# A change to a kernel

A Trainium2 kernel in raw Bass. Each change is traced through the code before it is run; then its result is given, and at the end why.

## The inputs

From the reference program:

~~~python
kernel_name = 'mk_vit_tower_postln_d1_tok_img1024_r4_6b3ebd'
~~~

The reference program's inputs, by name, type and shape:

~~~text
x: float32 [16, 3, 96, 96]
L0_tok_W_lin: float32 [256, 768]
L0_tok_b_lin: float32 [256]
L0_tok_class_token: float32 [1, 1, 256]
L0_tok_position_embeddings: float32 [1, 37, 256]
L0_attn_Wq: float32 [256, 1024]
L0_attn_Wk: float32 [256, 1024]
L0_attn_Wv: float32 [256, 512]
L0_attn_Wa: float32 [256, 8]
L0_attn_Wb: float32 [256, 8]
L0_attn_Wg: float32 [256, 512]
L0_attn_Wo: float32 [512, 256]
L0_attn_A_log: float32 [8]
L0_attn_dt_bias: float32 [8]
L0_attn_conv_q: float32 [1024, 4]
L0_attn_conv_k: float32 [1024, 4]
L0_attn_conv_v: float32 [512, 4]
L0_attn_o_norm_w: float32 [64]
L0_ffn_weight_q: int8 [256, 256]
L0_ffn_weight_scale: float32 [256]
L0_ffn_bias: float32 [256]
~~~

## The kernel

This version passes the check below. Parts that the changes do not touch are left out, as marked.

~~~python
from contextlib import ExitStack
import numpy as np
import concourse.bass as bass
from concourse import mybir
F32 = mybir.dt.float32
BF16 = mybir.dt.bfloat16
I8 = mybir.dt.int8
I32 = mybir.dt.int32
ALU = mybir.AluOpType
ACT = mybir.ActivationFunctionType
AX = mybir.AxisListType
P = 128
NSEQ, T, TP = 16, 37, 40
NT = NSEQ * TP
SPT = 3
TT = SPT * TP
NTILE = -(-NSEQ // SPT)
NTP = NTILE * TT
D = 256
DC = D // P
NF = 6
NPATCH = T - 1
H, KD, VD = 8, 128, 64
NPAIR = H // 2
KS = 4
BL = 10
NB = TP // BL
HSEQ = NSEQ // 2
HTOK = HSEQ * T
HALF = SPT * TT
EPS_NORM2 = 1e-12
EPS_RMS = 1e-5
EPS_LN = 1e-5
EPS_Q = 1e-6
MAGIC = 12582912.0
NR = (BL - 1) * (BL - 1)
TRI = 2 * BL
C_ID = 0
C_IDB = C_ID + P
C_ME = C_IDB + NT
C_MD = C_ME + NT
C_BO = C_MD + NT
C_LOC = C_BO + TT
C_TI = C_LOC + BL
C_END = C_TI + 2 * NTILE * BL
PART = 32
KPART = 2 * PART + H
def tiles_of(half):
    return [(n, min(TT, NT - n * TT), (n - half * SPT) * TT) for n in range(half * SPT, (half + 1) * SPT)]
ZEROED = 1 + 2 * 5 + 2 + 4 + 4
def first(pair):
    return isinstance(pair, int) and pair == 0
def rows_of(n):
    return min(TT, NT - n * TT)
def vit_layer(nc, xT, wlin, wq, wk, wv, wg, wab, wo, pos, vecs, taps, adt, onw, consts, sels, wffn, fvec, out):
    with ExitStack() as ctx:
        def sb(name, shape, dt=F32):
            return ctx.enter_context(nc.sbuf_tensor(name, shape, dt))
        def bank(name, dt=F32):
            return ctx.enter_context(nc.psum_tensor(name, [P, 2048 // mybir.dt.size(dt)], dt))
        def sem(name):
            return ctx.enter_context(nc.semaphore(name))
# ... lines 63 to 75 left out
        wo_sb = sb("wo_sb", [P, NPAIR, D])
        wf8 = sb("wf8", [P, DC * D // 4], I32)
        wf = sb("wf", [P, DC, D], BF16)
        fv_sb = sb("fv_sb", [TT, 2, D])
        idb16 = sb("idb16", [P, P], BF16)
        hT = sb("hT", [P, DC, NTP])
# ... lines 82 to 95 left out
        XPW = KS - 1 + NT
# ... lines 97 to 109 left out
        mhalf_c = sb("mhalf_c", [TT, 2 * NTILE])
# ... lines 111 to 114 left out
        EM = [EMs[:, h, :, :] for h in range(2)]
# ... lines 116 to 124 left out
        ZP = [ZPs[:, h, :, :, :] for h in range(2)]
        R = sb("R", [TT, NTILE, 2, VD])
# ... lines 127 to 133 left out
        OT = sb("OT", [P, NPAIR * NT])
# ... lines 135 to 139 left out
        h1, h1b = [tiles_in(x_sb[:, :, :].rearrange("p f n -> p (f n)"), j) for j in range(2)]
        hr = tiles_in(wlin_sb[:, :, :].rearrange("p f n -> p (f n)"))
        x2 = tiles_in(EMs[:, :, :, :].rearrange("p h m t -> p (h m t)"))
        res = sb("res", [TT, NTILE, D])
        f2 = tiles_in(ZPs[:, :, :, :, :].rearrange("p h n m t -> p (h n m t)"))
        st1 = sb("st1", [TT, NTILE, 6])
        mv1 = sb("mv1", [TT, NTILE, 2])
        rs1 = sb("rs1", [TT, NTILE])
        amax = sb("amax", [TT, NTILE])
        qs = sb("qs", [TT, NTILE])
        rqs = sb("rqs", [TT, NTILE])
        hq = sb("hq", [TT, NTILE, D], BF16)
        hqT = sb("hqT", [P, NTILE, DC, TT], BF16)
        st2 = sb("st2", [TT, NTILE, 6])
        mv2 = sb("mv2", [TT, NTILE, 2])
        ve = sb("ve", [TT, 2, NTILE])
        rs2 = sb("rs2", [TT, NTILE])
        nm1 = sb("nm1", [TT, NTILE])
        nmr = sb("nmr", [TT, NTILE])
        hello = sb("hello", [P, 1])
        ident = cst[:, C_ID:C_ID + P]
# ... lines 161 to 167 left out
        PA = [bank("PA0"), bank("PA1")]
        PS = [bank("PS0"), bank("PS1")]
        PR = ctx.enter_context(nc.psum_tensor("PR", [P, 2, 512], F32))
        PRF = PR[:, :, :].rearrange("p b n -> p (b n)")
        PQ = NTILE * NR
        PYV = ctx.enter_context(nc.psum_tensor("PYV", [P, 2, 512], F32))
        PY = [PYV[:, 0, :], PYV[:, 1, :]]
        PX = [PA[0], PA[1], PS[0], PS[1]]
        PSB = [PR[:, n, :].bitcast(BF16) for n in range(2)]
# ... lines 177 to 184 left out
        zeroed = sem("zeroed")
# ... lines 186 to 218 left out
        zp_copied = sem("zp_copied")
# ... lines 220 to 222 left out
        gate_silu = sem("gate_silu")
        osq_done = sem("osq_done")
        o_step = sem("o_step")
        og_made = sem("og_made")
# ... lines 227 to 229 left out
        ot_copied = sem("ot_copied")
        wo_ready = sem("wo_ready")
        ln1_step = sem("ln1_step")
        h1_made = sem("h1_made")
        q_step = sem("q_step")
        hr_made = sem("hr_made")
        hqT_made = sem("hqT_made")
        ffn_step = sem("ffn_step")
        ln2_step = sem("ln2_step")
        rs1_made = sem("rs1_made")
        h1b_made = sem("h1b_made")
        rs2_made = sem("rs2_made")
        nmr_made = sem("nmr_made")
        nm1_made = sem("nm1_made")
        hq_made = sem("hq_made")
        res_made = sem("res_made")
        x1_done = sem("x1_done")
        qT_done = sem("qT_done")
        ffn_done = sem("ffn_done")
        stored = sem("stored")
# ... lines 250 to 252 left out
        def _(sp):
            for j in range(NF):
                sp.dma_start(x_sb[:, j, :], xT[j]).then_inc(patch_loaded[j], 16)
                sp.dma_start(wlin_sb[:, j, :], wlin[j]).then_inc(patch_loaded[j], 16)
            sp.dma_start(cst[:, :], consts).then_inc(cst_loaded, 16)
            sp.dma_start(wg_sb[:, :], wg).then_inc(wg_loaded, 16)
            with sp.Fori(1, NPAIR) as q:
                sp.wait_ge(proj_done, q * 10 - 10 + 4)
                sp.dma_start(wk_sb[:, :, :], wk[bass.ds(q, 1)].rearrange("a p c n -> (a p) c n")).then_inc(wk_loaded, 16)
                sp.wait_ge(proj_done, q * 10 - 10 + 8)
                sp.dma_start(wq_sb[:, :, :], wq[bass.ds(q, 1)].rearrange("a p c n -> (a p) c n")).then_inc(wq_loaded, 16)
                sp.wait_ge(proj_done, q * 10)
                sp.dma_start(wv_sb[:, :, :], wv[bass.ds(q, 1)].rearrange("a p c n -> (a p) c n")).then_inc(wv_loaded, 16)
            for n in range(NTILE):
                r = rows_of(n)
                sp.wait_ge(res_made, n + 1)
                sp.dma_start(out[n * TT:n * TT + r, :], res[0:r, n, :]).then_inc(stored, 16)
            sp.wait_ge(stored, 16 * NTILE)
        @block.gpsimd
        def _(gp):
            gp.memset(hT[:, :, :], 0.0).then_inc(zeroed, 1)
            for c in range(5):
                gp.memset(xp[c][:, :], 0.0).then_inc(zeroed, 1)
                gp.memset(kqv[c][:, NT:], 0.0).then_inc(zeroed, 1)
            for h in range(2):
                gp.memset(qsq[h][:, NT:], 0.0).then_inc(zeroed, 1)
            for h in range(2):
                gp.memset(Xd[h][:, NT:], 0.0).then_inc(zeroed, 1)
                gp.memset(EM[h][:, :, NT:], 0.0).then_inc(zeroed, 1)
            gp.memset(half_c[:, :], 0.5).then_inc(zeroed, 1)
            gp.memset(mhalf_c[:, :], -0.5).then_inc(zeroed, 1)
            gp.memset(ones[:, :], 1.0).then_inc(zeroed, 1)
            gp.memset(parts[:, :], 0.0).then_inc(zeroed, 1)
            gp.wait_ge(cst_loaded, 16)
            gp.wait_ge(zeroed, ZEROED)
            def off_diagonal(h, v):
                gp.wait_ge(scores_read, v * 8 + 2 * h + 2)
                gp.tensor_tensor(EM[h][:, 0, 0:NT], Xf[h][:, :], mask_e, ALU.mult).then_inc(et_made, 1)
            def k_norm(v):
                gp.wait_ge(blk_step, v * 6 + 3)
                gp.tensor_tensor(kn[:, :], n2[:, :], half_c[:, :], ALU.pow).then_inc(kn_made, 1)
            def o_scale(h, u):
                gp.wait_ge(o_step, u * 4 + 2 * h + 2)
                gp.tensor_tensor(onrm[h][:, :], omean[h][:, :], mhalf_c[:, 0:NTILE], ALU.pow).then_inc(onrm_made, 1)
                gp.wait_ge(onrm_made, u * 2 + h + 1)
                gp.wait_ge(og_made, u * 2 + h + 1)
                gp.tensor_tensor(ogn[:, :, h, :], og[h][:, :, :],
                                 onrm[h][:, :].unsqueeze(2).broadcast_to([TT, NTILE, VD]),
                                 ALU.mult).then_inc(ogn_made, 1)
            def body(u, v):
                if v is not None:
                    off_diagonal(0, v)
                    off_diagonal(1, v)
                    k_norm(v)
                if u is not None:
                    o_scale(0, u)
                    o_scale(1, u)
            body(None, 0)
            with gp.Fori(0, NPAIR - 1) as p:
                body(p, p + 1)
            body(NPAIR - 1, None)
            gp.wait_ge(tail_loaded, 16 * 4)
            for n in range(NTILE + 2):
                if n < NTILE:
                    r = rows_of(n)
                    gp.wait_ge(ln1_step, 3 * n + 3)
                    gp.tensor_tensor(rs1[0:r, n:n + 1], ve[0:r, 0, n:n + 1], mhalf_c[0:r, 0:1], ALU.pow).then_inc(rs1_made, 1)
                if 1 <= n <= NTILE:
                    m = n - 1
                    r = rows_of(m)
                    gp.wait_ge(h1_made, m + 1)
                    gp.tensor_tensor(h1b[0:r, m, :], h1[0:r, m, :], fv_sb[0:r, 1, :], ALU.add).then_inc(h1b_made, 1)
                if n >= 2:
                    m = n - 2
                    r = rows_of(m)
                    gp.wait_ge(ln2_step, 3 * m + 3)
                    gp.tensor_tensor(rs2[0:r, m:m + 1], ve[0:r, 1, m:m + 1], mhalf_c[0:r, 0:1], ALU.pow).then_inc(rs2_made, 1)
        @block.scalar
        def _(act):
# ... lines 332 to 344 left out
            def copy_xp(c, half, w):
                act.wait_ge(proj_done, w * 10 + 2 * c + half + 1)
                if not first(w):
                    act.wait_ge(conv_tap[c], w * 3)
                dst = xp[c][:, KS - 1:XPW].rearrange("p (n t) -> p n t", t=TP)
                act.activation(dst[:, half * HSEQ:(half + 1) * HSEQ, 0:T],
                               PA[half][:, 0:HTOK].rearrange("p (n t) -> p n t", t=T),
                               ACT.Copy).then_inc(xp_copied, 1)
            def tap0(c, w):
                act.wait_ge(xp_copied, w * 10 + 2 * c + 2)
                if not first(w):
                    act.wait_ge(silu_done[c], w)
                act.activation(conv[c][:, 0:NT], xp[c][:, 0:NT], ACT.Copy,
                               scale=tap_sb[:, bass.ds(w * (5 * KS) + c * KS, 1)]).then_inc(conv0_made[c], 1)
            def silu(c, w):
                act.wait_ge(conv_tap[c], w * 3 + 3)
                if not first(w):
                    if c < 4:
                        act.wait_ge(scores_done, w * 8 - 2 + 2 * (c % 2))
                    else:
                        act.wait_ge(vtrans_done, w * 2)
                act.activation(kqv[c][:, 0:NT], conv[c][:, 0:NT], ACT.Silu).then_inc(silu_done[c], 1)
# ... lines 367 to 371 left out
            def gate_half(half, u):
                act.wait_ge(gate_done, u * 2 + half + 1)
                act.activation(gate[:, half * SPT:(half + 1) * SPT, :],
                               PA[half][0:TT, 0:SPT * 2 * VD].rearrange("p (n v) -> p n v", v=2 * VD),
                               ACT.Silu).then_inc(gate_silu, 1)
            def copy_zp(h, j, u):
                act.wait_ge(zp_done, u * 6 + 3 * h + j + 1)
                act.activation(ZP[h][:, 2 * j:2 * j + 2, :, :].rearrange("p n m t -> p (n m t)"),
                               PS[(3 * h + j) % 2][0:TT, 0:4 * TT], ACT.Copy).then_inc(zp_copied, 1)
            def square_o(h, u):
                act.wait_ge(solve_done, u * 8 + 6 + h + 1)
                act.activation(osq[h][:, :, :].rearrange("p n v -> p (n v)"), PY[h][0:TT, 0:NTILE * VD],
                               ACT.Square).then_inc(osq_done, 1)
            def copy_ot(half, u):
                act.wait_ge(otrans_done, u * 2 + half + 1)
                n = HALF if half == 0 else NT - HALF
                act.activation(OT[:, bass.ds(u * NT + half * HALF, n)], PA[half][:, 0:n],
                               ACT.Copy).then_inc(ot_copied, 1)
            act.wait_ge(small_loaded, 16 * 5)
            act.activation(expA[:, :], adt_sb[:, 0:1], ACT.Exp).then_inc(alpha_act, 1)
            act.wait_ge(zeroed, ZEROED)
            copy_xp(0, 0, 0)
            copy_xp(0, 1, 0)
# ... lines 395 to 421 left out
            def body(u, v, w):
                U, V, W = u is not None, v is not None, w is not None
                if W: copy_xp(0, 0, w)
                if U: copy_zp(0, 0, u)
                if U: copy_zp(0, 1, u)
                if W: copy_xp(0, 1, w)
                if U: copy_zp(0, 2, u)
                if U: copy_zp(1, 0, u)
                if V: silu(2, v)
                if U: copy_zp(1, 1, u)
                if U: copy_zp(1, 2, u)
                if V: square_q(0, v)
                if W: tap0(0, w)
                if V: silu(3, v)
                if W: copy_xp(1, 0, w)
                if V: square_q(1, v)
                if W: copy_xp(1, 1, w)
                if V: silu(4, v)
                if W: tap0(1, w)
                if W: copy_xp(2, 0, w)
                if W: copy_xp(2, 1, w)
                if W: tap0(2, w)
                if U: square_o(0, u)
                if U: square_o(1, u)
                if U: gate_half(0, u)
                if U: gate_half(1, u)
                if W: silu(0, w)
                if W: copy_xp(3, 0, w)
                if W: copy_xp(3, 1, w)
                if W: tap0(3, w)
                if W: silu(1, w)
                if W: copy_xp(4, 0, w)
                if W: copy_xp(4, 1, w)
                if U: copy_ot(0, u)
                if U: copy_ot(1, u)
                if W: tap0(4, w)
# ... lines 458 to 461 left out
            body(NPAIR - 1, None, None)
            for n in range(NTILE + 3):
                if n < NTILE:
                    r = rows_of(n)
                    act.wait_ge(ln1_step, 3 * n + 3)
                    act.wait_ge(nm1_made, n + 1)
                    act.activation(h1[0:r, n, :], PX[n % 4][0:r, 0:D], ACT.Identity, bias=nm1[0:r, n:n + 1],
                                   scale=rs1[0:r, n:n + 1]).then_inc(h1_made, 1)
                if 1 <= n <= NTILE:
                    m = n - 1
                    r = rows_of(m)
                    act.wait_ge(q_step, 3 * m + 3)
                    act.activation(hr[0:r, m, :], h1[0:r, m, :], ACT.Copy, bias=MAGIC, scale=rqs[0:r, m:m + 1]).then_inc(hr_made, 1)
                    act.wait_ge(hr_made, m + 1)
                    act.activation(hq[0:r, m, :], hr[0:r, m, :], ACT.Copy, bias=-MAGIC).then_inc(hq_made, 1)
                if n >= 3:
                    m = n - 3
                    r = rows_of(m)
                    act.wait_ge(nmr_made, m + 1)
                    act.activation(res[0:r, m, :], x2[0:r, m, :], ACT.Identity, bias=nmr[0:r, m:m + 1],
                                   scale=rs2[0:r, m:m + 1]).then_inc(res_made, 1)
        @block.vector
        def _(dve):
            dve.wait_ge(small_loaded, 16 * 5)
            for m in range(DC):
                dve.tensor_scalar(posb[:, m, :], pos_sb[:, m, 1:T], vec_sb[:, 0, m:m + 1], None, ALU.add).then_inc(h_step, 1)
            dve.tensor_tensor(clsp[:, :], vec_sb[:, 1, :], pos_sb[:, :, 0], ALU.add).then_inc(h_step, 1)
            dve.wait_ge(zeroed, ZEROED)
            dve.wait_ge(h_step, 3)
            hv = hT[:, :, 0:NT].rearrange("p c (n t) -> p c n t", t=TP)
# ... lines 492 to 634 left out
            def y_round(h, j, u):
                dve.wait_ge(solve_done, u * 8 + 2 * j + h + 1)
                dve.tensor_tensor(y[h][:, :, :], R[:, :, h, :],
                                  PY[h][0:TT, 0:NTILE * VD].rearrange("p (n v) -> p n v", v=VD),
                                  ALU.subtract).then_inc(y_made, 1)
            def o_gate(h, u):
                dve.wait_ge(osq_done, u * 2 + h + 1)
                dve.wait_ge(gate_silu, u * 2 + 2)
                dve.tensor_tensor(og[h][:, :, :], PY[h][0:TT, 0:NTILE * VD].rearrange("p (n v) -> p n v", v=VD),
                                  gate[:, :, h * VD:(h + 1) * VD], ALU.mult).then_inc(og_made, 1)
# ... lines 645 to 652 left out
            def body(u, v, w):
                U, V, W = u is not None, v is not None, w is not None
# ... lines 655 to 705 left out
            body(NPAIR - 2, NPAIR - 1, None)
            dve.wait_ge(tail_loaded, 16 * 4)
            dve.tensor_scalar(wo_sb[:, :, :], wo_sb[:, :, :], onw_sb[:, 0:1], None, ALU.mult).then_inc(wo_ready, 1)
            dve.tensor_copy(wf[:, :, :].rearrange("p c n -> p (c n)"), wf8[:, :].bitcast(I8)).then_inc(wo_ready, 1)
            dve.tensor_copy(idb16[:, :], ident).then_inc(wo_ready, 1)
            body(NPAIR - 1, None, None)
            def stats(n):
                r = rows_of(n)
                dve.wait_ge(x1_done, n + 1)
                dve.bn_stats(st1[0:r, n, :], PX[n % 4][0:r, 0:D]).then_inc(ln1_step, 1)
                dve.wait_ge(ln1_step, 3 * n + 1)
                dve.bn_aggr(mv1[0:r, n, :], st1[0:r, n, :]).then_inc(ln1_step, 1)
                dve.wait_ge(ln1_step, 3 * n + 2)
                dve.tensor_scalar(ve[0:r, 0, n:n + 1], mv1[0:r, n, 1:2], EPS_LN, None, ALU.add).then_inc(ln1_step, 1)
            def centre(n, mv, rs, nm, made, done):
                r = rows_of(n)
                dve.wait_ge(made, n + 1)
                dve.scalar_tensor_tensor(nm[0:r, n:n + 1], mv[0:r, n, 0:1], -1.0, rs[0:r, n:n + 1],
                                         ALU.mult, ALU.mult).then_inc(done, 1)
            def q_scale(n):
                r = rows_of(n)
                dve.wait_ge(h1_made, n + 1)
                dve.tensor_reduce(amax[0:r, n:n + 1], h1[0:r, n, :], AX.X, ALU.max, apply_absolute_value=True).then_inc(q_step, 1)
                dve.wait_ge(q_step, 3 * n + 1)
                dve.tensor_scalar(qs[0:r, n:n + 1], amax[0:r, n:n + 1], EPS_Q, 1.0 / 127.0, ALU.max, ALU.mult).then_inc(q_step, 1)
                dve.wait_ge(q_step, 3 * n + 2)
                dve.reciprocal(rqs[0:r, n:n + 1], qs[0:r, n:n + 1]).then_inc(q_step, 1)
            def clip(n):
                r = rows_of(n)
                dve.wait_ge(qT_done, n + 1)
                dve.tensor_scalar(hqT[:, n, :, 0:r], PSB[n % 2][:, 0:DC * TT].rearrange("p (c t) -> p c t", c=DC)[:, :, 0:r],
                                  -128.0, 127.0, ALU.max, ALU.min).then_inc(hqT_made, 1)
            def ln2(n):
                r = rows_of(n)
                dve.wait_ge(ffn_done, n + 1)
                dve.scalar_tensor_tensor(f2[0:r, n, :], PY[n % 2][0:r, 0:D], qs[0:r, n:n + 1], fv_sb[0:r, 0, :],
                                         ALU.mult, ALU.mult).then_inc(ffn_step, 1)
                dve.wait_ge(ffn_step, 2 * n + 1)
                dve.wait_ge(h1b_made, n + 1)
                dve.tensor_tensor(x2[0:r, n, :], f2[0:r, n, :], h1b[0:r, n, :], ALU.add).then_inc(ffn_step, 1)
                dve.wait_ge(ffn_step, 2 * n + 2)
                dve.bn_stats(st2[0:r, n, :], x2[0:r, n, :]).then_inc(ln2_step, 1)
                dve.wait_ge(ln2_step, 3 * n + 1)
                dve.bn_aggr(mv2[0:r, n, :], st2[0:r, n, :]).then_inc(ln2_step, 1)
                dve.wait_ge(ln2_step, 3 * n + 2)
                dve.tensor_scalar(ve[0:r, 1, n:n + 1], mv2[0:r, n, 1:2], EPS_LN, None, ALU.add).then_inc(ln2_step, 1)
            for n in range(NTILE + 4):
                if n < NTILE:
                    stats(n)
                if 1 <= n <= NTILE:
                    centre(n - 1, mv1, rs1, nm1, rs1_made, nm1_made)
                if 2 <= n <= NTILE + 1:
                    clip(n - 2)
                if 1 <= n <= NTILE:
                    q_scale(n - 1)
                if 2 <= n <= NTILE + 1:
                    ln2(n - 2)
                if 3 <= n <= NTILE + 2:
                    centre(n - 3, mv2, rs2, nmr, rs2_made, nmr_made)
        @block.tensor
        def _(pe):
            for j in range(NF):
                pe.wait_ge(patch_loaded[j], 32)
                for m in range(DC):
                    for half in range(2):
                        n = HSEQ * NPATCH
                        mm = pe.matmul((PA, PS)[m][half][:, 0:n], wlin_sb[:, j, m * P:(m + 1) * P],
                                       x_sb[:, j, half * n:(half + 1) * n], start=(j == 0), stop=(j == NF - 1))
            mm.then_inc(patch_done, 1)
            w_of = ((wk_sb, 0), (wk_sb, 1), (wq_sb, 0), (wq_sb, 1), (wv_sb, 0))
            landed = (wk_loaded, wk_loaded, wq_loaded, wq_loaded, wv_loaded)
            read = [None, None]
            def take(half, sem, value):
                if read[half] is not None:
                    pe.wait_ge(*read[half])
                read[half] = (sem, value)
            def project(c, half, w):
                if half == 0:
                    pe.wait_ge(landed[c], w * 16 + 16)
                wt, h = w_of[c]
                take(half, xp_copied, w * 10 + 2 * c + half + 1)
                for k in range(DC):
                    mm = pe.matmul(PA[half][:, 0:HTOK], wt[:, k, h * KD:(h + 1) * KD],
                                   hT[:, k, 0:NT].rearrange("p (n t) -> p n t", t=TP)[:, half * HSEQ:(half + 1) * HSEQ, 0:T],
                                   start=(k == 0), stop=(k == DC - 1))
                mm.then_inc(proj_done, 1)
            def gates(half, u):
                take(half, gate_silu, u * 2 + half + 1)
                for i, (n, _, _) in enumerate(tiles_of(half)):
                    for k in range(DC):
                        mm = pe.matmul(PA[half][0:TT, i * 2 * VD:(i + 1) * 2 * VD], hT[:, k, n * TT:(n + 1) * TT],
                                       wg_sb[:, bass.ds((u * DC + k) * (2 * VD), 2 * VD)], start=(k == 0), stop=(k == DC - 1))
                mm.then_inc(gate_done, 1)
# ... lines 799 to 842 left out
            def scores(k, v, u):
                q, h, half = k // 4, (k // 2) % 2, k % 2
                if k >= 2:
                    pe.wait_ge(scores_read, v * 8 + k - 1)
                elif u is not None:
                    pe.wait_ge(zp_copied, u * 6 + 5 + k)
                if half == 0:
                    pe.wait_ge(silu_done[2 * q + h], v + 1)
                    if q:
                        pe.wait_ge(silu_done[h], v + 1)
                for n, cols, off in tiles_of(half):
                    mm = pe.matmul(PS[k % 2][0:TT, off:off + cols], kT[h][:, n * TT:(n + 1) * TT],
                                   (kT, qT)[q][h][:, n * TT:n * TT + cols], start=True, stop=True)
                mm.then_inc(scores_done, 1)
# ... lines 857 to 861 left out
            def zp(h, j, u):
                i = 3 * h + j
                if j == 0:
                    pe.wait_ge(t0_made, u * 2 + h + 1)
                    pe.wait_ge(et_made, u * 2 + h + 1)
                if i < 2:
                    pe.wait_ge(scores_read, u * 8 + 8)
                else:
                    pe.wait_ge(zp_copied, u * 6 + i - 1)
                for n in (2 * j, 2 * j + 1):
                    mm = pe.matmul(PS[i % 2][0:TT, (n % 2) * 2 * TT:(n % 2 + 1) * 2 * TT], T0[h][:, n * TT:(n + 1) * TT],
                                   EM[h][:, :, n * TT:(n + 1) * TT], start=True, stop=True)
                mm.then_inc(zp_done, 1)
            def solve(h, j, u):
                if j == 0:
                    pe.wait_ge(zp_copied, u * 6 + 3 * h + 3)
                    pe.wait_ge(r_made, u * 4 + 4)
                else:
                    pe.wait_ge(y_made, u * 6 + 2 * (j - 1) + h + 1)
                for n in range(NTILE):
                    mm = pe.matmul(PY[h][0:TT, n * VD:(n + 1) * VD], ZP[h][:, n, 1 if j == NB - 1 else 0, :],
                                   y[h][:, n, :] if j else R[:, n, h, :], start=True, stop=True)
                mm.then_inc(solve_done, 1)
            def o_trans(half, u):
                pe.wait_ge(ogn_made, u * 2 + 2)
                take(half, ot_copied, u * 2 + half + 1)
                for n, cols, off in tiles_of(half):
                    mm = pe.transpose(PA[half][:, off:off + cols],
                                      ogn[0:cols, n, :, :].rearrange("p h v -> p (h v)"), cst[0:cols, C_ID:C_ID + cols])
                mm.then_inc(otrans_done, 1)
            def body(u, v, w):
                U, V, W = u is not None, v is not None, w is not None
                if V: spread_alpha(0, v)
                if W: project(0, 0, w)
                if U: zp(0, 0, u)
                if V: spread_alpha(1, v)
                if U: zp(0, 1, u)
                if W: project(0, 1, w)
                if U: zp(0, 2, u)
                if U: zp(1, 0, u)
                if U: solve(0, 0, u)
                if U: zp(1, 1, u)
                if U: zp(1, 2, u)
                if W: project(1, 0, w)
                if V: scores(0, v, u)
                if V: scores(1, v, u)
                if U: solve(1, 0, u)
                if V: scores(2, v, u)
                if U: solve(0, 1, u)
                if V: scores(3, v, u)
                if W: project(1, 1, w)
                if U: solve(1, 1, u)
                if V: scores(4, v, u)
                if V: scores(5, v, u)
                if W: project(2, 0, w)
                if U: solve(0, 2, u)
                if V: scores(6, v, u)
                if W: project(2, 1, w)
                if U: solve(1, 2, u)
                if V: q_norm(v)
                if V: scores(7, v, u)
                if V: v_trans(0, v)
                if V: v_trans(1, v)
                if U: solve(0, 3, u)
                if V: replicate(0, v)
                if V: replicate(1, v)
                if U: solve(1, 3, u)
                if U: gates(0, u)
                if U: gates(1, u)
                if W: project(3, 0, w)
                if W: project(3, 1, w)
                if W: project(4, 0, w)
                if W: project(4, 1, w)
                if U: o_trans(0, u)
                if U: o_trans(1, u)
# ... lines 937 to 942 left out
            body(NPAIR - 1, None, None)
            pe.wait_ge(wo_ready, 3)
            pe.wait_ge(ot_copied, 2 * NPAIR)
            def attn_out(n):
                r = rows_of(n)
                if n >= 4:
                    pe.wait_ge(h1_made, n - 3)
                for k in range(NPAIR):
                    pe.matmul(PX[n % 4][0:r, 0:D], OT[:, k * NT + n * TT:k * NT + n * TT + r], wo_sb[:, k, :],
                              start=(k == 0), stop=False)
                for c in range(DC):
                    mm = pe.matmul(PX[n % 4][0:r, c * P:(c + 1) * P], hT[:, c, n * TT:n * TT + r], ident,
                                   start=False, stop=(c == DC - 1))
                mm.then_inc(x1_done, 1)
            def q_trans(n):
                r = rows_of(n)
                pe.wait_ge(hq_made, n + 1)
                if n >= 2:
                    pe.wait_ge(hqT_made, n - 1)
                for c in range(DC):
                    mm = pe.transpose(PSB[n % 2][:, c * TT:c * TT + r], hq[0:r, n, c * P:(c + 1) * P], idb16[0:r, 0:r])
                mm.then_inc(qT_done, 1)
            def ffn(n):
                r = rows_of(n)
                pe.wait_ge(hqT_made, n + 1)
                if n >= 2:
                    pe.wait_ge(ffn_step, 2 * (n - 2) + 1)
                for c in range(DC):
                    mm = pe.matmul(PY[n % 2][0:r, 0:D], hqT[:, n, c, 0:r], wf[:, c, :], start=(c == 0), stop=(c == DC - 1))
                mm.then_inc(ffn_done, 1)
            for n in range(4):
                attn_out(n)
            for n in range(NTILE):
                q_trans(n)
                if n + 4 < NTILE:
                    attn_out(n + 4)
                ffn(n)
def constants():
# ... lines 981 to 985 left out
    c[0:TT, C_IDB:C_IDB + NT] = np.tile(np.eye(TT), (1, NTILE))[:, 0:NT]
    c[0:TT, C_ME:C_ME + NT] = np.tile(~own, (1, NTILE))[:, 0:NT]
    c[0:TT, C_MD:C_MD + NT] = np.tile(own, (1, NTILE))[:, 0:NT]
    c[0:TT, C_BO:C_BO + TT] = own
    c[0:TT, C_LOC:C_LOC + BL] = loc[:, None] == np.arange(BL)[None]
    c[0:TT, C_TI:C_TI + 2 * NTILE * BL] = np.tile(loc[:, None] == np.arange(BL)[None], (1, 2 * NTILE))
# ... lines 992 to 999 left out
def kernel(**inputs):
# ... lines 1001 to 1027 left out
    args = [nc.dram_tensor(k, v.shape, mybir.dt.from_np(v.dtype), kind="ExternalInput").ap() for k, v in arrays.items()]
    out = nc.dram_tensor("out_slots", (NT, D), F32, kind="ExternalOutput").ap()
# ... lines 1030 to 1033 left out
~~~

## The check

Each version is built for the chip and then run in the instruction-level simulator with its race detector on. The run must end, and the outputs must be finite and agree with the reference within bounds. A version can fail by a data race, a semaphore race, a deadlock, NaN or inf, wrong values, a read of memory that it has not written, or a refusal by the build. The simulator fills memory that was never written with NaN and refuses most reads of bytes that still belong to an earlier tile. The race detector takes semaphore waits and drains, with what follows from them, as order. Queue order serves between TensorE's matmuls and transposes, except in the row-tile case below; on another engine it does not order a compute instruction's write after an earlier compute instruction's read, whatever the distance. It also counts as data races, when nothing orders them, two engines on one PSUM bank and 32-partition quadrant, reads included; two matmuls from different row tiles of one tiling mode into one bank and quadrant; and two Pool instructions in which different Q7 cores both read or both write the same 16 partitions, the cores being counted from each operand's start partition. A wait on an engine's compute instruction covers its earlier compute instructions. Most reads of SBUF or PSUM bytes last written under another tensor's name are refused, padding included.

## Change 1, to the kernel above

~~~diff
--- before.py
+++ after.py
@@ -45,11 +45,15 @@
 C_END = C_TI + 2 * NTILE * BL
 PART = 32
 KPART = 2 * PART + H
+LN_STEPS = 2 * SPT + 1
+Q_STEPS = SPT + 2
 def tiles_of(half):
     return [(n, min(TT, NT - n * TT), (n - half * SPT) * TT) for n in range(half * SPT, (half + 1) * SPT)]
-ZEROED = 1 + 2 * 5 + 2 + 4 + 4
+ZEROED = 2 + 2 * 5 + 2 + 4 + 4
 def first(pair):
     return isinstance(pair, int) and pair == 0
+def last(pair):
+    return isinstance(pair, int) and pair == NPAIR - 1
 def rows_of(n):
     return min(TT, NT - n * TT)
 def vit_layer(nc, xT, wlin, wq, wk, wv, wg, wab, wo, pos, vecs, taps, adt, onw, consts, sels, wffn, fvec, out):
@@ -131,7 +135,7 @@
         onrm = [sb(f"onrm{h}", [TT, NTILE]) for h in range(2)]
         og = [sb(f"og{h}", [TT, NTILE, VD]) for h in range(2)]
         ogn = sb("ogn", [TT, NTILE, 2, VD])
-        OT = sb("OT", [P, NPAIR * NT])
+        OT = sb("OT", [P, NPAIR * NTP])
         zflat = ZPs[0:H, :, :, :, :].rearrange("p h n m t -> p (h n m t)")
         zabs, zexp, zln, zpos = [zflat[:, j * NT:(j + 1) * NT] for j in range(4)]
         zsp = Xf[0][0:H, :]
@@ -172,8 +176,13 @@
         PQ = NTILE * NR
         PYV = ctx.enter_context(nc.psum_tensor("PYV", [P, 2, 512], F32))
         PY = [PYV[:, 0, :], PYV[:, 1, :]]
-        PX = [PA[0], PA[1], PS[0], PS[1]]
-        PSB = [PR[:, n, :].bitcast(BF16) for n in range(2)]
+        def in_group(banks, n):
+            i = n % SPT
+            return banks[i // 2][0:TT, (i % 2) * D:(i % 2 + 1) * D]
+        PX = [in_group(PA, n) if n < SPT else in_group((PR[:, 0, :], PR[:, 1, :]), n) for n in range(NTILE)]
+        PF = [in_group(PY, n) for n in range(NTILE)]
+        PQT = [PS[n // SPT][:, :].bitcast(BF16)[:, (n % SPT) * DC * TT:(n % SPT + 1) * DC * TT]
+               .rearrange("p (c t) -> p c t", c=DC) for n in range(NTILE)]
         small_loaded = sem("small_loaded")
         cst_loaded = sem("cst_loaded")
         sel_loaded = sem("sel_loaded")
@@ -263,14 +272,18 @@
                 sp.dma_start(wq_sb[:, :, :], wq[bass.ds(q, 1)].rearrange("a p c n -> (a p) c n")).then_inc(wq_loaded, 16)
                 sp.wait_ge(proj_done, q * 10)
                 sp.dma_start(wv_sb[:, :, :], wv[bass.ds(q, 1)].rearrange("a p c n -> (a p) c n")).then_inc(wv_loaded, 16)
-            for n in range(NTILE):
-                r = rows_of(n)
-                sp.wait_ge(res_made, n + 1)
-                sp.dma_start(out[n * TT:n * TT + r, :], res[0:r, n, :]).then_inc(stored, 16)
-            sp.wait_ge(stored, 16 * NTILE)
+            tiled = out[0:NT // TT * TT, :].rearrange("(n p) d -> p n d", p=TT)
+            sp.wait_ge(res_made, SPT)
+            sp.dma_start(tiled[:, 0:SPT, :], res[:, 0:SPT, :]).then_inc(stored, 16)
+            sp.wait_ge(res_made, NTILE - 1)
+            sp.dma_start(tiled[:, SPT:NTILE - 1, :], res[:, SPT:NTILE - 1, :]).then_inc(stored, 16)
+            sp.wait_ge(res_made, NTILE)
+            sp.dma_start(out[(NTILE - 1) * TT:NT, :], res[0:rows_of(NTILE - 1), NTILE - 1, :]).then_inc(stored, 16)
+            sp.wait_ge(stored, 16 * 3)
         @block.gpsimd
         def _(gp):
             gp.memset(hT[:, :, :], 0.0).then_inc(zeroed, 1)
+            gp.memset(OT[:, :].rearrange("p (k t) -> p k t", t=NTP)[:, :, NT:], 0.0).then_inc(zeroed, 1)
             for c in range(5):
                 gp.memset(xp[c][:, :], 0.0).then_inc(zeroed, 1)
                 gp.memset(kqv[c][:, NT:], 0.0).then_inc(zeroed, 1)
@@ -312,21 +325,20 @@
                 body(p, p + 1)
             body(NPAIR - 1, None)
             gp.wait_ge(tail_loaded, 16 * 4)
-            for n in range(NTILE + 2):
-                if n < NTILE:
-                    r = rows_of(n)
-                    gp.wait_ge(ln1_step, 3 * n + 3)
-                    gp.tensor_tensor(rs1[0:r, n:n + 1], ve[0:r, 0, n:n + 1], mhalf_c[0:r, 0:1], ALU.pow).then_inc(rs1_made, 1)
-                if 1 <= n <= NTILE:
-                    m = n - 1
-                    r = rows_of(m)
-                    gp.wait_ge(h1_made, m + 1)
-                    gp.tensor_tensor(h1b[0:r, m, :], h1[0:r, m, :], fv_sb[0:r, 1, :], ALU.add).then_inc(h1b_made, 1)
-                if n >= 2:
-                    m = n - 2
-                    r = rows_of(m)
-                    gp.wait_ge(ln2_step, 3 * m + 3)
-                    gp.tensor_tensor(rs2[0:r, m:m + 1], ve[0:r, 1, m:m + 1], mhalf_c[0:r, 0:1], ALU.pow).then_inc(rs2_made, 1)
+            def deviation(g, norm):
+                step, rs, made = ((ln1_step, rs1, rs1_made), (ln2_step, rs2, rs2_made))[norm]
+                gp.wait_ge(step, (g + 1) * LN_STEPS)
+                gp.tensor_tensor(rs[:, g * SPT:(g + 1) * SPT], ve[:, norm, g * SPT:(g + 1) * SPT],
+                                 mhalf_c[:, 0:SPT], ALU.pow).then_inc(made, 1)
+            def with_bias(n):
+                gp.wait_ge(h1_made, n + 1)
+                gp.tensor_tensor(h1b[:, n, :], h1[:, n, :], fv_sb[:, 1, :], ALU.add).then_inc(h1b_made, 1)
+            deviation(0, 0)
+            deviation(1, 0)
+            for n in range(NTILE):
+                with_bias(n)
+            deviation(0, 1)
+            deviation(1, 1)
         @block.scalar
         def _(act):
             act.dma_start(pos_sb[:, :, :], pos).then_inc(small_loaded, 16)
@@ -371,6 +383,8 @@
                 act.activation(qsq[h][:, 0:NT], qT[h][:, 0:NT], ACT.Square).then_inc(sq_done, 1)
             def gate_half(half, u):
                 act.wait_ge(gate_done, u * 2 + half + 1)
+                if last(u):
+                    act.wait_ge(og_made, u * 2)
                 act.activation(gate[:, half * SPT:(half + 1) * SPT, :],
                                PA[half][0:TT, 0:SPT * 2 * VD].rearrange("p (n v) -> p n v", v=2 * VD),
                                ACT.Silu).then_inc(gate_silu, 1)
@@ -385,7 +399,7 @@
             def copy_ot(half, u):
                 act.wait_ge(otrans_done, u * 2 + half + 1)
                 n = HALF if half == 0 else NT - HALF
-                act.activation(OT[:, bass.ds(u * NT + half * HALF, n)], PA[half][:, 0:n],
+                act.activation(OT[:, bass.ds(u * NTP + half * HALF, n)], (PS if last(u) else PA)[half][:, 0:n],
                                ACT.Copy).then_inc(ot_copied, 1)
             act.wait_ge(small_loaded, 16 * 5)
             act.activation(expA[:, :], adt_sb[:, 0:1], ACT.Exp).then_inc(alpha_act, 1)
@@ -430,6 +444,8 @@
                 if V: silu(2, v)
                 if U: copy_zp(1, 1, u)
                 if U: copy_zp(1, 2, u)
+                if U and not W: gate_half(0, u)
+                if U and not W: gate_half(1, u)
                 if V: square_q(0, v)
                 if W: tap0(0, w)
                 if V: silu(3, v)
@@ -443,8 +459,8 @@
                 if W: tap0(2, w)
                 if U: square_o(0, u)
                 if U: square_o(1, u)
-                if U: gate_half(0, u)
-                if U: gate_half(1, u)
+                if U and W: gate_half(0, u)
+                if U and W: gate_half(1, u)
                 if W: silu(0, w)
                 if W: copy_xp(3, 0, w)
                 if W: copy_xp(3, 1, w)
@@ -452,6 +468,8 @@
                 if W: silu(1, w)
                 if W: copy_xp(4, 0, w)
                 if W: copy_xp(4, 1, w)
+                if U and not W: gate_half(0, v)
+                if U and not W: gate_half(1, v)
                 if U: copy_ot(0, u)
                 if U: copy_ot(1, u)
                 if W: tap0(4, w)
@@ -459,27 +477,42 @@
             with act.Fori(0, NPAIR - 2) as p:
                 body(p, p + 1, p + 2)
             body(NPAIR - 2, NPAIR - 1, None)
-            body(NPAIR - 1, None, None)
-            for n in range(NTILE + 3):
-                if n < NTILE:
-                    r = rows_of(n)
-                    act.wait_ge(ln1_step, 3 * n + 3)
-                    act.wait_ge(nm1_made, n + 1)
-                    act.activation(h1[0:r, n, :], PX[n % 4][0:r, 0:D], ACT.Identity, bias=nm1[0:r, n:n + 1],
-                                   scale=rs1[0:r, n:n + 1]).then_inc(h1_made, 1)
-                if 1 <= n <= NTILE:
-                    m = n - 1
-                    r = rows_of(m)
-                    act.wait_ge(q_step, 3 * m + 3)
-                    act.activation(hr[0:r, m, :], h1[0:r, m, :], ACT.Copy, bias=MAGIC, scale=rqs[0:r, m:m + 1]).then_inc(hr_made, 1)
-                    act.wait_ge(hr_made, m + 1)
-                    act.activation(hq[0:r, m, :], hr[0:r, m, :], ACT.Copy, bias=-MAGIC).then_inc(hq_made, 1)
-                if n >= 3:
-                    m = n - 3
-                    r = rows_of(m)
-                    act.wait_ge(nmr_made, m + 1)
-                    act.activation(res[0:r, m, :], x2[0:r, m, :], ACT.Identity, bias=nmr[0:r, m:m + 1],
-                                   scale=rs2[0:r, m:m + 1]).then_inc(res_made, 1)
+            for h in range(2):
+                for j in range(3):
+                    copy_zp(h, j, NPAIR - 1)
+            square_o(0, NPAIR - 1)
+            square_o(1, NPAIR - 1)
+            copy_ot(0, NPAIR - 1)
+            copy_ot(1, NPAIR - 1)
+            def norm1(n):
+                act.wait_ge(nm1_made, n // SPT + 1)
+                act.activation(h1[:, n, :], PX[n], ACT.Identity, bias=nm1[:, n:n + 1],
+                               scale=rs1[:, n:n + 1]).then_inc(h1_made, 1)
+            def rounded(n):
+                act.wait_ge(q_step, (n // SPT + 1) * Q_STEPS)
+                act.activation(hr[:, n, :], h1[:, n, :], ACT.Copy, bias=MAGIC, scale=rqs[:, n:n + 1]).then_inc(hr_made, 1)
+            def integers(n):
+                act.wait_ge(hr_made, n + 1)
+                act.activation(hq[:, n, :], hr[:, n, :], ACT.Copy, bias=-MAGIC).then_inc(hq_made, 1)
+            def norm2(n):
+                act.wait_ge(nmr_made, n // SPT + 1)
+                act.activation(res[:, n, :], x2[:, n, :], ACT.Identity, bias=nmr[:, n:n + 1],
+                               scale=rs2[:, n:n + 1]).then_inc(res_made, 1)
+            for n in range(SPT):
+                norm1(n)
+            for g in range(2):
+                t = g * SPT
+                rounded(t)
+                rounded(t + 1)
+                integers(t)
+                rounded(t + 2)
+                integers(t + 1)
+                integers(t + 2)
+                if g == 0:
+                    for n in range(SPT, NTILE):
+                        norm1(n)
+            for n in range(NTILE):
+                norm2(n)
         @block.vector
         def _(dve):
             dve.wait_ge(small_loaded, 16 * 5)
@@ -703,65 +736,76 @@
             body(None, 0, 1)
             with dve.Fori(0, NPAIR - 2) as p:
                 body(p, p + 1, p + 2)
-            body(NPAIR - 2, NPAIR - 1, None)
             dve.wait_ge(tail_loaded, 16 * 4)
             dve.tensor_scalar(wo_sb[:, :, :], wo_sb[:, :, :], onw_sb[:, 0:1], None, ALU.mult).then_inc(wo_ready, 1)
             dve.tensor_copy(wf[:, :, :].rearrange("p c n -> p (c n)"), wf8[:, :].bitcast(I8)).then_inc(wo_ready, 1)
             dve.tensor_copy(idb16[:, :], ident).then_inc(wo_ready, 1)
-            body(NPAIR - 1, None, None)
-            def stats(n):
-                r = rows_of(n)
-                dve.wait_ge(x1_done, n + 1)
-                dve.bn_stats(st1[0:r, n, :], PX[n % 4][0:r, 0:D]).then_inc(ln1_step, 1)
-                dve.wait_ge(ln1_step, 3 * n + 1)
-                dve.bn_aggr(mv1[0:r, n, :], st1[0:r, n, :]).then_inc(ln1_step, 1)
-                dve.wait_ge(ln1_step, 3 * n + 2)
-                dve.tensor_scalar(ve[0:r, 0, n:n + 1], mv1[0:r, n, 1:2], EPS_LN, None, ALU.add).then_inc(ln1_step, 1)
-            def centre(n, mv, rs, nm, made, done):
-                r = rows_of(n)
-                dve.wait_ge(made, n + 1)
-                dve.scalar_tensor_tensor(nm[0:r, n:n + 1], mv[0:r, n, 0:1], -1.0, rs[0:r, n:n + 1],
-                                         ALU.mult, ALU.mult).then_inc(done, 1)
-            def q_scale(n):
-                r = rows_of(n)
-                dve.wait_ge(h1_made, n + 1)
-                dve.tensor_reduce(amax[0:r, n:n + 1], h1[0:r, n, :], AX.X, ALU.max, apply_absolute_value=True).then_inc(q_step, 1)
-                dve.wait_ge(q_step, 3 * n + 1)
-                dve.tensor_scalar(qs[0:r, n:n + 1], amax[0:r, n:n + 1], EPS_Q, 1.0 / 127.0, ALU.max, ALU.mult).then_inc(q_step, 1)
-                dve.wait_ge(q_step, 3 * n + 2)
-                dve.reciprocal(rqs[0:r, n:n + 1], qs[0:r, n:n + 1]).then_inc(q_step, 1)
-            def clip(n):
-                r = rows_of(n)
-                dve.wait_ge(qT_done, n + 1)
-                dve.tensor_scalar(hqT[:, n, :, 0:r], PSB[n % 2][:, 0:DC * TT].rearrange("p (c t) -> p c t", c=DC)[:, :, 0:r],
-                                  -128.0, 127.0, ALU.max, ALU.min).then_inc(hqT_made, 1)
-            def ln2(n):
-                r = rows_of(n)
-                dve.wait_ge(ffn_done, n + 1)
-                dve.scalar_tensor_tensor(f2[0:r, n, :], PY[n % 2][0:r, 0:D], qs[0:r, n:n + 1], fv_sb[0:r, 0, :],
-                                         ALU.mult, ALU.mult).then_inc(ffn_step, 1)
-                dve.wait_ge(ffn_step, 2 * n + 1)
-                dve.wait_ge(h1b_made, n + 1)
-                dve.tensor_tensor(x2[0:r, n, :], f2[0:r, n, :], h1b[0:r, n, :], ALU.add).then_inc(ffn_step, 1)
-                dve.wait_ge(ffn_step, 2 * n + 2)
-                dve.bn_stats(st2[0:r, n, :], x2[0:r, n, :]).then_inc(ln2_step, 1)
-                dve.wait_ge(ln2_step, 3 * n + 1)
-                dve.bn_aggr(mv2[0:r, n, :], st2[0:r, n, :]).then_inc(ln2_step, 1)
-                dve.wait_ge(ln2_step, 3 * n + 2)
-                dve.tensor_scalar(ve[0:r, 1, n:n + 1], mv2[0:r, n, 1:2], EPS_LN, None, ALU.add).then_inc(ln2_step, 1)
-            for n in range(NTILE + 4):
-                if n < NTILE:
-                    stats(n)
-                if 1 <= n <= NTILE:
-                    centre(n - 1, mv1, rs1, nm1, rs1_made, nm1_made)
-                if 2 <= n <= NTILE + 1:
-                    clip(n - 2)
-                if 1 <= n <= NTILE:
-                    q_scale(n - 1)
-                if 2 <= n <= NTILE + 1:
-                    ln2(n - 2)
-                if 3 <= n <= NTILE + 2:
-                    centre(n - 3, mv2, rs2, nmr, rs2_made, nmr_made)
+            body(NPAIR - 2, NPAIR - 1, None)
+            for j in range(NB - 1):
+                y_round(0, j, NPAIR - 1)
+                y_round(1, j, NPAIR - 1)
+            for h in range(2):
+                o_norm(h, NPAIR - 1)
+                o_gate(h, NPAIR - 1)
+            def group(g):
+                return range(g * SPT, (g + 1) * SPT)
+            def bank_full(n):
+                return n + 2 if n % SPT == 0 else n + 1
+            def moments(g, norm, step):
+                st, mv = ((st1, mv1), (st2, mv2))[norm]
+                for i, n in enumerate(group(g)):
+                    dve.wait_ge(step, g * LN_STEPS + i + 1)
+                    dve.bn_aggr(mv[:, n, :], st[:, n, :]).then_inc(step, 1)
+                dve.wait_ge(step, g * LN_STEPS + 2 * SPT)
+                dve.tensor_scalar(ve[:, norm, g * SPT:(g + 1) * SPT], mv[:, g * SPT:(g + 1) * SPT, 1],
+                                  EPS_LN, None, ALU.add).then_inc(step, 1)
+            def stats(g):
+                for n in group(g):
+                    dve.wait_ge(x1_done, bank_full(n))
+                    dve.bn_stats(st1[:, n, :], PX[n]).then_inc(ln1_step, 1)
+                moments(g, 0, ln1_step)
+            def centre(g, mv, rs, nm, made, done):
+                t = slice(g * SPT, (g + 1) * SPT)
+                dve.wait_ge(made, g + 1)
+                dve.scalar_tensor_tensor(nm[:, t], mv[:, t, 0], -1.0, rs[:, t], ALU.mult, ALU.mult).then_inc(done, 1)
+            def q_scale(g):
+                t = slice(g * SPT, (g + 1) * SPT)
+                for n in group(g):
+                    dve.wait_ge(h1_made, n + 1)
+                    dve.tensor_reduce(amax[:, n:n + 1], h1[:, n, :], AX.X, ALU.max, apply_absolute_value=True).then_inc(q_step, 1)
+                dve.wait_ge(q_step, g * Q_STEPS + SPT)
+                dve.tensor_scalar(qs[:, t], amax[:, t], EPS_Q, 1.0 / 127.0, ALU.max, ALU.mult).then_inc(q_step, 1)
+                dve.wait_ge(q_step, g * Q_STEPS + SPT + 1)
+                dve.reciprocal(rqs[:, t], qs[:, t]).then_inc(q_step, 1)
+            def clip(g):
+                for n in group(g):
+                    dve.wait_ge(qT_done, (g + 1) * SPT)
+                    dve.tensor_scalar(hqT[:, n, :, :], PQT[n], -128.0, 127.0, ALU.max, ALU.min).then_inc(hqT_made, 1)
+            def ln2(g):
+                for n in group(g):
+                    dve.wait_ge(ffn_done, bank_full(n))
+                    dve.scalar_tensor_tensor(f2[:, n, :], PF[n], qs[:, n:n + 1], fv_sb[:, 0, :],
+                                             ALU.mult, ALU.mult).then_inc(ffn_step, 1)
+                for i, n in enumerate(group(g)):
+                    dve.wait_ge(ffn_step, g * 2 * SPT + i + 1)
+                    dve.wait_ge(h1b_made, n + 1)
+                    dve.tensor_tensor(x2[:, n, :], f2[:, n, :], h1b[:, n, :], ALU.add).then_inc(ffn_step, 1)
+                for i, n in enumerate(group(g)):
+                    dve.wait_ge(ffn_step, g * 2 * SPT + SPT + i + 1)
+                    dve.bn_stats(st2[:, n, :], x2[:, n, :]).then_inc(ln2_step, 1)
+                moments(g, 1, ln2_step)
+            stats(0)
+            stats(1)
+            centre(0, mv1, rs1, nm1, rs1_made, nm1_made)
+            centre(1, mv1, rs1, nm1, rs1_made, nm1_made)
+            q_scale(0)
+            clip(0)
+            q_scale(1)
+            ln2(0)
+            clip(1)
+            centre(0, mv2, rs2, nmr, rs2_made, nmr_made)
+            ln2(1)
+            centre(1, mv2, rs2, nmr, rs2_made, nmr_made)
         @block.tensor
         def _(pe):
             for j in range(NF):
@@ -884,9 +928,12 @@
                 mm.then_inc(solve_done, 1)
             def o_trans(half, u):
                 pe.wait_ge(ogn_made, u * 2 + 2)
-                take(half, ot_copied, u * 2 + half + 1)
+                if last(u):
+                    pe.wait_ge(zp_copied, u * 6 + 6)
+                else:
+                    take(half, ot_copied, u * 2 + half + 1)
                 for n, cols, off in tiles_of(half):
-                    mm = pe.transpose(PA[half][:, off:off + cols],
+                    mm = pe.transpose((PS if last(u) else PA)[half][:, off:off + cols],
                                       ogn[0:cols, n, :, :].rearrange("p h v -> p (h v)"), cst[0:cols, C_ID:C_ID + cols])
                 mm.then_inc(otrans_done, 1)
             def body(u, v, w):
@@ -902,6 +949,8 @@
                 if U: solve(0, 0, u)
                 if U: zp(1, 1, u)
                 if U: zp(1, 2, u)
+                if U and not W: gates(0, u)
+                if U and not W: gates(1, u)
                 if W: project(1, 0, w)
                 if V: scores(0, v, u)
                 if V: scores(1, v, u)
@@ -922,12 +971,14 @@
                 if V: scores(7, v, u)
                 if V: v_trans(0, v)
                 if V: v_trans(1, v)
+                if U and not W: gates(0, v)
+                if U and not W: gates(1, v)
                 if U: solve(0, 3, u)
                 if V: replicate(0, v)
                 if V: replicate(1, v)
                 if U: solve(1, 3, u)
-                if U: gates(0, u)
-                if U: gates(1, u)
+                if U and W: gates(0, u)
+                if U and W: gates(1, u)
                 if W: project(3, 0, w)
                 if W: project(3, 1, w)
                 if W: project(4, 0, w)
@@ -940,43 +991,56 @@
                 body(p, p + 1, p + 2)
             read[:] = [(conv0_made[4], NPAIR), (conv0_made[4], NPAIR)]
             body(NPAIR - 2, NPAIR - 1, None)
-            body(NPAIR - 1, None, None)
             pe.wait_ge(wo_ready, 3)
-            pe.wait_ge(ot_copied, 2 * NPAIR)
-            def attn_out(n):
-                r = rows_of(n)
-                if n >= 4:
-                    pe.wait_ge(h1_made, n - 3)
-                for k in range(NPAIR):
-                    pe.matmul(PX[n % 4][0:r, 0:D], OT[:, k * NT + n * TT:k * NT + n * TT + r], wo_sb[:, k, :],
-                              start=(k == 0), stop=False)
+            def attn_out(n, pairs):
+                if 0 in pairs:
+                    for c in range(DC):
+                        pe.matmul(PX[n][:, c * P:(c + 1) * P], hT[:, c, n * TT:(n + 1) * TT], ident,
+                                  start=(c == 0 and n % SPT % 2 == 0), stop=False)
+                for k in pairs:
+                    mm = pe.matmul(PX[n], OT[:, k * NTP + n * TT:k * NTP + (n + 1) * TT], wo_sb[:, k, :],
+                                   start=False, stop=(k == NPAIR - 1 and n % SPT != 0))
+                return mm
+            early = range(NPAIR - 1)
+            u = NPAIR - 1
+            zp(0, 0, u)
+            zp(0, 1, u)
+            pe.wait_ge(ot_copied, 2 * u)
+            attn_out(0, early)
+            zp(0, 2, u)
+            zp(1, 0, u)
+            solve(0, 0, u)
+            zp(1, 1, u)
+            zp(1, 2, u)
+            attn_out(1, early)
+            for j in range(NB - 1):
+                solve(1, j, u)
+                solve(0, j + 1, u)
+            solve(1, NB - 1, u)
+            for n in range(2, NTILE):
+                attn_out(n, early)
+            o_trans(0, u)
+            o_trans(1, u)
+            for n in range(NTILE):
+                pe.wait_ge(ot_copied, 2 * u + n // SPT + 1)
+                attn_out(n, (u,)).then_inc(x1_done, 1)
+            def q_trans(n):
+                pe.wait_ge(hq_made, n + 1)
                 for c in range(DC):
-                    mm = pe.matmul(PX[n % 4][0:r, c * P:(c + 1) * P], hT[:, c, n * TT:n * TT + r], ident,
-                                   start=False, stop=(c == DC - 1))
-                mm.then_inc(x1_done, 1)
-            def q_trans(n):
-                r = rows_of(n)
-                pe.wait_ge(hq_made, n + 1)
-                if n >= 2:
-                    pe.wait_ge(hqT_made, n - 1)
-                for c in range(DC):
-                    mm = pe.transpose(PSB[n % 2][:, c * TT:c * TT + r], hq[0:r, n, c * P:(c + 1) * P], idb16[0:r, 0:r])
+                    mm = pe.transpose(PQT[n][:, c, :], hq[:, n, c * P:(c + 1) * P], idb16[0:TT, 0:TT])
                 mm.then_inc(qT_done, 1)
             def ffn(n):
-                r = rows_of(n)
                 pe.wait_ge(hqT_made, n + 1)
-                if n >= 2:
-                    pe.wait_ge(ffn_step, 2 * (n - 2) + 1)
+                if n >= SPT:
+                    pe.wait_ge(ffn_step, SPT)
                 for c in range(DC):
-                    mm = pe.matmul(PY[n % 2][0:r, 0:D], hqT[:, n, c, 0:r], wf[:, c, :], start=(c == 0), stop=(c == DC - 1))
+                    mm = pe.matmul(PF[n], hqT[:, n, c, :], wf[:, c, :], start=(c == 0), stop=(c == DC - 1))
                 mm.then_inc(ffn_done, 1)
-            for n in range(4):
-                attn_out(n)
-            for n in range(NTILE):
-                q_trans(n)
-                if n + 4 < NTILE:
-                    attn_out(n + 4)
-                ffn(n)
+            for g in range(2):
+                for n in range(g * SPT, (g + 1) * SPT):
+                    q_trans(n)
+                for n in range(g * SPT, (g + 1) * SPT):
+                    ffn(n)
 def constants():
     c = np.zeros((P, C_END), np.float32)
     r = np.arange(TT)
~~~

### Trace

1. Hunks in order.
- Constants: `LN_STEPS` = 7, `Q_STEPS` = 5, `ZEROED` = 22, and `last(pair)`.
- `OT` grows from 2560 to 2880 columns.
- PSUM views: `PX` in PA and PR, `PF` in PYV, `PQT` in PS.
- SP: three output DMAs.
- Pool: memset of OT padding, grouped `deviation`, `with_bias`.
- ACT: gate halves moved, `copy_ot` of the last pair reads PS, unrolled last pair, grouped tail.
- DVE: `wo_ready` work before `body(NPAIR - 2, NPAIR - 1, None)`, unrolled last pair, grouped tail.
- PE: gates moved, last `o_trans` into PS, `attn_out` split into early and late pairs, grouped `q_trans` and `ffn`.

2. Counts. Memsets: hT, OT, 10, 2, 4, 4 = 22 = `ZEROED`. The OT view is [128, 4, 720], padding 640:720; `copy_ot` writes k*720 to k*720+640, so nothing overlaps. ACT waits `zeroed` before any `ot_copied`, so PE's wait `ot_copied` 6 carries the padding memset. OT adds 1280 bytes per partition; the full sum cannot be formed.

3. Does tile 5 now read unwritten rows? hT[:, c, 600:720] and OT columns 600:720 of each pair are written or zero. Rows 40..119 of x1 are 0; variance 0 plus 1e-5 gives a finite power, h1 = 0, amax 0 raised to 1e-6, and rqs about 1.3e8 times 0. The output takes only `res[0:rows_of(5), 5, :]`, 40 rows. Finite and never stored.

4. Is `gate` overwritten while still being read? In ACT body(2, 3, None), `gate_half(0, 2)` now precedes `square_o(0, 2)`, losing the solve chain, and `last(2)` is false. But ACT ran `copy_ot(1, 1)` earlier, on `otrans_done` 4; PE's `o_trans` waits `ogn_made` 4, and Pool's ogn waits `og_made` 4. `o_gate(1, 1)` has therefore read gate. `gate_half(0, 3)` waits `og_made` 6, both reads of pair 2. Ordered.

5. PA and the moved gates. `gates(0, 2)` takes (conv0_made[4], 4), set before the call; ACT has passed that tap. `v_trans(0, 3)` and `(1, 3)` wait `gate_silu` 5 and 6; `gates(0, 3)` and `gates(1, 3)` wait `r_made` 14 and 16; `o_trans(0, 2)` and `(1, 2)` wait `gate_silu` 7 and 8. `gate_half(0, 3)` needs `og_made` 6, thus solve(1, 3, 2), which PE issues after gates(1, 3); those gates need `r_made` 16, from DVE's `rhs(1, 3)`, which DVE issues before `o_gate`, and, through `v_trans`, `gate_silu` 6, reached early in ACT's body. After `gate_half(·, 3)` ACT has only `copy_ot`. No cycle in printed lines. Where v_trans and replicate write is left out.

6. Last pair, PE against ACT and DVE. `solve_done` order is (0,0),(1,0),(0,1)...(1,3), matching u*8+2j+h+1 = 25..32. DVE issues y_round for j = 0..2, `y_made` 19..24; solve(1, 3) waits 24. `zp` waits: i = 2 needs `zp_copied` 19, i = 5 needs 22; `solve(0, 0)` needs 21, and zp(0,0), (0,1), (0,2) precede it. ACT copies all six in order. It closes without a deadlock.

7. Who still uses PA and PR when `attn_out` writes there? attn_out(0, early) waits `ot_copied` 6, both PA reads. Tiles 3..5 enter PR after solve(1, 3), whose `y_made` 24 covers all DVE body work before it; ACT's body is covered by `zp_copied`. Last `o_trans` into PS waits `zp_copied` 24, the last PS reads.

8. Written bits. Tile 0: the c = 0 matmul starts and clears bank PA[0] over four quadrants; c = 1 overwrites on clear bits. Tile 1 has no start, and columns 256:512 are still clear, since only zp (PS) and solve (PY) run between. Tile 2 starts in PA[1], tile 3 in PR bank 0, tile 4 follows with no start, tile 5 starts in PR bank 1. The Trainium skill's PSUM page permits exactly this: one first flag per bank and quadrant, disjoint columns. Late matmuls add.

9. Bank sharing with readers. `bank_full` gives 2, 2, 3, 5, 5, 6, so DVE reads PA[0] only after tiles 0 and 1 are complete. ACT's `norm1` follows nm1, later than both stats groups. ffn(3) waits `ffn_step` 3, all PF reads of group 0. ffn(1)'s start clears bits, not tile 0's finished data.

10. PQT: three tiles of 240 bf16 end at 720 of 1024. The PSUM page says a 2-byte transpose writes pairs; runs of 120 start at multiples of 240 bytes, even and aligned. `qT_done` 3 precedes reads of PS[0]; group 1 goes to PS[1]. ACT's `copy_ot` reads of PS precede `hq_made`, which `q_trans` awaits.

11. Tail counters. ln1: stats 1..3, aggr 4..6, add 7; group 1 ends at 14. q_step: 5 then 10. ffn_step: 3+3 per group, with waits 1..3 and 4..6, then 7..12. ln2 goes 7, 14. Every same-engine result has its wait.

12. Tail cycle? DVE: stats 0, 1, centres, q_scale(0), clip(0) on hq 1..3, q_scale(1) on h1 4..6. ACT does norm1(3..5) after integers(2), needing nothing later. ln2(0) needs h1b 1..3 and ffn 2, 2, 3; PE does ffn(0..2) before q_trans(3). centre(0, mv2) needs deviation(0, 1), which follows with_bias(5), h1_made 6, and ln2_step 7. All are available. ffn(3) needs ffn_step 3, earlier than clip(1).

13. Output DMAs: tiled is [120, 5, 256]; 0:3 after `res_made` 3, 3:5 after 5, 40 rows after 6; `stored` 48. DVE's early `tail_loaded` wait depends on DMA issues that are left out; the printed ACT and SP bodies issue none late. `tiles_in` is also left out, and h1[:, n, :] presumes it gives 120 partitions.

14. Forecast: no fault follows from printed lines. The riskiest new access is the early `gate_half(0, 2)` write of gate, closed by `gp.wait_ge(og_made, u * 2 + h + 1)` through `copy_ot(1, 1)`. The remaining doubt is the left-out PSUM homes of the pair's middle stages and the size of `tiles_in`. A pass is expected.

Verdict before the run: it passes the check (chance of passing: 82 in 100).

### Result

The version passed the check.

## Why change 1 passed

A near version failed with a data race:

~~~text
PsumBankConflict: PSUM bank conflict (core 0): DVE READ(PA0) and the earlier PE WRITE(PA0) both use PSUM bank 0, partitions 0-31, and nothing orders them: the earlier instruction is PE instruction #656 and engine DVE is only synchronized with PE instructions through #655.
Prior Instruction I-2402 :  PE Matmult wait:S[ot_copied]>=7 out=[dt.float32@PA0_set+256:[[512, 120], [1, 256]]] in=[dt.float32@wo_sb_set+768:[[1024, 128], [1, 256]], dt.float32@OT_set+2280:[[2880, 128], [1, 120]]] start_tensor_calc=False stop_tensor_calc=True tile_size=(128, 128) tile_position=(0, 0)  update:S[x1_done]++1
[cut]
~~~

From that version to this one (the hunks that bear on the fault; 8 others are left out):

~~~diff
--- before.py
+++ after.py
@@ -748,4 +750,6 @@
             def group(g):
                 return range(g * SPT, (g + 1) * SPT)
+            def bank_full(n):
+                return n + 2 if n % SPT == 0 else n + 1
             def moments(g, norm, step):
                 st, mv = ((st1, mv1), (st2, mv2))[norm]
@@ -758,5 +762,5 @@
             def stats(g):
                 for n in group(g):
-                    dve.wait_ge(x1_done, n + 1)
+                    dve.wait_ge(x1_done, bank_full(n))
                     dve.bn_stats(st1[:, n, :], PX[n]).then_inc(ln1_step, 1)
                 moments(g, 0, ln1_step)
@@ -776,9 +780,9 @@
             def clip(g):
                 for n in group(g):
-                    dve.wait_ge(qT_done, n + 1)
+                    dve.wait_ge(qT_done, (g + 1) * SPT)
                     dve.tensor_scalar(hqT[:, n, :, :], PQT[n], -128.0, 127.0, ALU.max, ALU.min).then_inc(hqT_made, 1)
             def ln2(g):
                 for n in group(g):
-                    dve.wait_ge(ffn_done, n + 1)
+                    dve.wait_ge(ffn_done, bank_full(n))
                     dve.scalar_tensor_tensor(f2[:, n, :], PF[n], qs[:, n:n + 1], fv_sb[:, 0, :],
                                              ALU.mult, ALU.mult).then_inc(ffn_step, 1)
~~~

Tiles 0 and 1 share a bank: `in_group(PA, n)` puts both in PA[0], columns 0:256 and 256:512, so DVE's read of a finished tile 0 can meet PE still writing tile 1.

The near version waited `dve.wait_ge(x1_done, n + 1)`, which is 1 for tile 0. The message names that pair. DVE reads PA0 while covered only through PE #655; PE #656 writes `PA0_set+256` from `OT_set+2280`. Since 3*720 + 120 = 2280, #656 is tile 1's matmul for pair 3. Disjoint columns do not help: the deciding rule, in the message and the Trainium skill's PSUM page alike, is one bank and one 32-partition quadrant.

`return n + 2 if n % SPT == 0 else n + 1` makes `stats` wait for 2, 2, 3, 5, 5, 6, so each read starts after the last write to its bank. PE's waits in that phase are on `ot_copied` and need nothing from `stats`, so the longer wait adds no cycle. Tiles 3 and 4 share PR's first bank the same way.

The near version's `qT_done` and `ffn_done` waits of `n + 1` show the same pattern on PS and PY; how those would have been reported is not run. Here `clip` waits for `(g + 1) * SPT` and `ln2` for `bank_full(n)`.

On a chip. No chip run of this version is shown, and a pass in the simulator leaves that open.

The trace in hindsight. The forecast was right. Step 9 decided it: it recounted `bank_full` as 2, 2, 3, 5, 5, 6 and tied the first value to reading PA[0] only once tiles 0 and 1 are complete. Step 10 covered PS through `qT_done` 3. Step 14 named the early `gate_half(0, 2)` as the riskiest access; its chain through `ogn_made` 4 holds, but the near run broke at the shared bank instead. Steps 5, 13 and 14 left open the middle stages' PSUM homes, the issue of `tail_loaded`'s DMAs and the shape from `tiles_in`; under this check the pass settles all three, as well as the SBUF total left unsummed in step 2.

To carry over. When a change packs two result tiles into one PSUM bank and quadrant, check that the first tile's reader waits for the last write to the bank, not just for its own tile, or that the later write waits for that read. Disjoint columns do not prevent the conflict.
